# Gated cross-attention followed by a gated feed-forward layer with block quantisation

A Trainium2 kernel in raw Bass, and a series of changes to it. Each change is traced through the code, then its result is given.

The kernel works on pairs of batches. `ps_gate` holds 1,024 columns and fills `silu` of width I, so I is 1,024 and `CH`, which equals `PAIRS`, is 8. An attention phase (`step_a`) runs projections, scores, softmax, value product, latent normalisation and gated residual, while the feed-forward weights are quantised and transposed beside it. A feed-forward phase (`step_b`) then quantises the normalised `x2`, runs gate, up and down matmuls and stores `y`. TensorE, ScalarE, VectorE, GpSimd and the sync queue each run their own software-pipelined instruction stream. They share double-buffered SBUF tensors, and the first three also share one PSUM tensor of eight banks, whose views are reused between steps and phases, and counting semaphores are what order the engines.

## The inputs

The reference program's inputs, by name, type and shape:

~~~text
x: float32 [16, 128, 256]
ctx_2048: float32 [16, 128, 256]
g_xattn: float32 [1]
g_ffn: float32 [1]
L0_xattn_theta_w: float32 [64, 128]
L0_xattn_theta_b: float32 [64]
L0_xattn_phi_w: float32 [64, 128]
L0_xattn_phi_b: float32 [64]
L0_xattn_g_w: float32 [64, 128]
L0_xattn_g_b: float32 [64]
L0_xattn_ln_gamma: float32 [64, 256]
L0_xattn_ln_beta: float32 [64, 256]
L0_xattn_out_w: float32 [128, 64]
L0_xattn_out_b: float32 [128]
L0_ffn_w_gate: float32 [1024, 256]
L0_ffn_w_up: float32 [1024, 256]
L0_ffn_w_down: float32 [256, 1024]
~~~

## The kernel

This version passes the check below.

~~~python
import concourse.bass as bass
from concourse import mybir
from contextlib import ExitStack
def gated_cross_attention_mx_ffn(nc, x, ctx_in, g_xattn, g_ffn, theta_w, theta_b, phi_w, phi_b, g_w, g_b,
                                 ln_gamma, ln_beta, out_w, out_b, w_gate, w_up, w_down, y):
    F32, BF16, I32, FP8 = mybir.dt.float32, mybir.dt.bfloat16, mybir.dt.int32, mybir.dt.float8e4
    ALU, ACT, AX = mybir.AluOpType, mybir.ActivationFunctionType, mybir.AxisListType
    B, D, T = x.shape
    L = theta_w.shape[0]
    I = w_gate.shape[0]
    P = 128
    assert D == P and 2 * L == P and B % 2 == 0 and T == 2 * P
    PAIRS = B // 2
    HT = T // P
    EPS = 1e-5
    MXB = 32
    NB = T // MXB
    GRP = I // T
    CH = I // P
    assert CH == PAIRS
    EXPONENT = 0x7F800000
    TINY = 2.0 ** -120
    stack = ExitStack()
    with stack:
        def sb(name, shape, dt=F32):
            return stack.enter_context(nc.sbuf_tensor(name, shape, dt))
        def sem(name):
            return stack.enter_context(nc.semaphore(name))
        nat_tp = sb("nat_tp", [P, D])
        nat_g = sb("nat_g", [L, D])
        nat_ow = sb("nat_ow", [P, 2, L])
        bias_theta = sb("bias_theta", [P, 1])
        bias_phi = sb("bias_phi", [P, 1])
        bias_g = sb("bias_g", [P, L])
        bias_out = sb("bias_out", [P, 1])
        gamma = sb("gamma", [P, T])
        beta = sb("beta", [P, T])
        gates = sb("gates", [P, 2])
        tanh_g = sb("tanh_g", [P, 2])
        ident = sb("ident", [P, P])
        ident16 = sb("ident16", [P, P], BF16)
        avg = sb("avg", [P, P])
        neg_half = sb("neg_half", [P, B])
        eps = sb("eps", [P, B])
        neg_one = sb("neg_one", [P, B])
        projT = sb("projT", [P, 5 * L])
        thetaT, phiT, gT = projT[:, 0:L], projT[:, L:2 * L], projT[:, 2 * L:3 * L]
        outT = projT[:, 3 * L:5 * L]
        xin = [sb(f"xin{s}", [P, 2, T]) for s in range(2)]
        cin = [sb(f"cin{s}", [P, 2, T]) for s in range(2)]
        st1 = sb("st1", [P, 2, 6])
        mv1 = [sb(f"mv1_{s}", [P, 2, 2]) for s in range(2)]
        ve1 = [sb(f"ve1_{s}", [P, 2]) for s in range(2)]
        rstd1 = [sb(f"rstd1_{s}", [P, 2]) for s in range(2)]
        nmean1 = sb("nmean1", [P, 2])
        shift1 = [sb(f"shift1_{s}", [P, 2]) for s in range(2)]
        xn1 = [sb(f"xn1_{s}", [P, 2, T]) for s in range(2)]
        thph = sb("thph", [P, 2, T])
        gx = [sb(f"gx{s}", [P, 2, HT, L]) for s in range(2)]
        nmax = [sb(f"nmax{s}", [P, 2 * HT]) for s in range(2)]
        rsum = [sb(f"rsum{s}", [P, 2 * HT]) for s in range(2)]
        rinv = [sb(f"rinv{s}", [P, 2 * HT]) for s in range(2)]
        prob = [sb(f"prob{s}", [P, 2, HT, T]) for s in range(2)]
        probT = sb("probT", [P, 2, HT, T])
        st2 = sb("st2", [P, 6])
        mv2 = sb("mv2", [P, 2])
        lat_stat = sb("lat_stat", [P, 2])
        mom = [sb(f"mom{s}", [P, 2]) for s in range(2)]
        negvar = sb("negvar", [P, 1])
        ve2 = sb("ve2", [P, 1])
        rstd2 = sb("rstd2", [P, 1])
        lna = sb("lna", [P, T])
        lnb = sb("lnb", [P, T])
        hlat = sb("hlat", [P, T])
        gctx = sb("gctx", [P, 2, T])
        x2 = sb("x2", [P, B, T])
        st3 = sb("st3", [P, 2, 6])
        mv3_pair = sb("mv3_pair", [P, 2, 2])
        mv3 = sb("mv3", [P, B, 2])
        ve3 = sb("ve3", [P, B])
        rstd3 = sb("rstd3", [P, B])
        nmean3 = sb("nmean3", [P, B])
        shift3 = sb("shift3", [P, B])
        wraw = [sb(f"wraw{s}", [P, 3, T]) for s in range(2)]
        wamax = sb("wamax", [P, 3 * NB])
        wpow = sb("wpow", [P, 3 * NB])
        wscale = sb("wscale", [P, 3 * NB])
        wscale16 = [sb(f"wscale16_{s}", [P, 3 * NB], BF16) for s in range(2)]
        wrecip = [sb(f"wrecip{s}", [P, 3 * NB]) for s in range(2)]
        wy = [sb(f"wy{s}", [P, 3 * T]) for s in range(2)]
        wmagic = [sb(f"wmagic{s}", [P, 3 * T]) for s in range(2)]
        wt = sb("wt", [P, 3 * T])
        wq = [sb(f"wq{s}", [P, 3 * T]) for s in range(2)]
        wclip = sb("wclip", [P, 3, MXB, NB], BF16)
        wqb = sb("wqb", [P, 3, MXB, NB], BF16)
        wT = sb("wT", [P, 6, CH, P], BF16)
        XG, IG = 2, 2 * GRP
        NG = XG + IG
        raw = [sb(f"raw{s}", [P, NG * T]) for s in range(2)]
        amax = sb("amax", [P, NG * NB])
        apow = sb("apow", [P, NG * NB])
        ascale = sb("ascale", [P, NG * NB])
        ascale16 = sb("ascale16", [P, NG * NB], BF16)
        arecip = sb("arecip", [P, NG * NB])
        q8 = sb("q8", [P, NG * T], FP8)
        qclip = sb("qclip", [P, NG * T], BF16)
        quant = sb("quant", [P, NG, HT, P], BF16)
        xqT = [sb(f"xqT{s}", [P, 2, HT, P], BF16) for s in range(2)]
        silu = [sb(f"silu{s}", [P, I]) for s in range(2)]
        iqT = [sb(f"iqT{s}", [P, CH, P], BF16) for s in range(2)]
        yout = [sb(f"yout{s}", [P, 2, T]) for s in range(2)]
        ps = stack.enter_context(nc.psum_tensor("ps", [P, 8, 512], F32))
        ps_thph = ps[:, 0, :].rearrange("p (a t) -> p a t", a=2)
        ps_g = ps[:, 1, 0:T]
        ps_tx = ps[:, 6, 0:T]
        ps_sc = ps[:, 2:4, :].rearrange("p b (a s) -> p b a s", a=HT)
        ps_pT = ps[:, 4:6, :].rearrange("p b (a t) -> p b a t", a=HT)
        ps_mom = ps[:, 7, 0:2]
        ps_out = ps[:, 6:8, T:2 * T]
        ps_wT16 = [ps[:, 4 + m // 3, 320:512].bitcast(BF16)[:, (m % 3) * P:(m % 3 + 1) * P] for m in range(6)]
        ps_wT_all = ps[:, 4:6, 320:512].bitcast(BF16)
        ps_projT = ps[:, 4, 0:5 * L]
        ps_gate = ps[:, 2:4, :].rearrange("p b n -> p (b n)")
        ps_up = ps[:, 6:8, :].rearrange("p b n -> p (b n)")
        ps_iT = [ps[:, 4 + t, :].bitcast(BF16).rearrange("p (c n) -> p c n", n=P) for t in range(2)]
        ps_xT = ps[:, 0, 0:T].bitcast(BF16).rearrange("p (c n) -> p c n", n=P)
        ps_dn = ps[:, 1, :].rearrange("p (t h) -> p t h", t=2)
        proj_in, param_in, gate_in = sem("proj_in"), sem("param_in"), sem("gate_in")
        bias_in, bias_g_in = sem("bias_in"), sem("bias_g_in")
        x_in = [sem(f"x_in{s}") for s in range(2)]
        c_in = [sem(f"c_in{s}") for s in range(2)]
        w_in = [sem(f"w_in{s}") for s in range(2)]
        y_out = [sem(f"y_out{s}") for s in range(2)]
        zeroed, ident_ok, const_ok, projT_mm, projT_ok, tanh_ok = (
            sem("zeroed"), sem("ident_ok"), sem("const_ok"), sem("projT_mm"), sem("projT_ok"), sem("tanh_ok"))
        zeroed_avg, avg_ok = sem("zeroed_avg"), sem("avg_ok")
        N_PARAM = 5
        ln1_bn, ln1_mv, ln1_ve, ln1_rstd, xn1_ok = sem("ln1_bn"), sem("ln1_mv"), sem("ln1_ve"), sem("ln1_rstd"), sem("xn1_ok")
        ln1_nmean, ln1_shift = sem("ln1_nmean"), sem("ln1_shift")
        theta_mm, phi_mm, g_mm, thph_ok, g_ok = sem("theta_mm"), sem("phi_mm"), sem("g_mm"), sem("thph_ok"), sem("g_ok")
        score_mm, max_ok, exp_ok, rinv_ok, norm_ok = sem("score_mm"), sem("max_ok"), sem("exp_ok"), sem("rinv_ok"), sem("norm_ok")
        probT_mm, probT_ok, pv_mm = sem("probT_mm"), sem("probT_ok"), sem("pv_mm")
        tx_bn, tx_mv, tx_stat, mom_mm, mom_ok, negvar_ok = (
            sem("tx_bn"), sem("tx_mv"), sem("tx_stat"), sem("mom_mm"), sem("mom_ok"), sem("negvar_ok"))
        tx_ve, tx_rstd, lna_ok, lnb_ok, hlat_ok, out_mm = (
            sem("tx_ve"), sem("tx_rstd"), sem("lna_ok"), sem("lnb_ok"), sem("hlat_ok"), sem("out_mm"))
        gctx_ok, x2pre_ok, x2_ok, ln3_bn, ln3_mv = sem("gctx_ok"), sem("x2pre_ok"), sem("x2_ok"), sem("ln3_bn"), sem("ln3_mv")
        w_amax, w_pow, w_scale, w_recip, w_y, w_exp, w_magic = (
            sem("w_amax"), sem("w_pow"), sem("w_scale"), sem("w_recip"), sem("w_y"), sem("w_exp"), sem("w_magic"))
        w_t, w_q, w_clip, w_qb, wT_mm, wT_ok = sem("w_t"), sem("w_q"), sem("w_clip"), sem("w_qb"), sem("wT_mm"), sem("wT_ok")
        ln3_aggr = sem("ln3_aggr")
        ln3_ve, ln3_rstd, ln3_nmean, ln3_shift = sem("ln3_ve"), sem("ln3_rstd"), sem("ln3_nmean"), sem("ln3_shift")
        xn3_ok = sem("xn3_ok")
        q_amax, q_pow, q_scale, q_recip, q_q8, q_clip, q_ok = (
            sem("q_amax"), sem("q_pow"), sem("q_scale"), sem("q_recip"), sem("q_q8"), sem("q_clip"), sem("q_ok"))
        xqT_mm, xqT_ok = sem("xqT_mm"), sem("xqT_ok")
        gate_mm, up_mm, silu_ok, inter_ok = sem("gate_mm"), sem("up_mm"), sem("silu_ok"), sem("inter_ok")
        iqT_mm, iqT_ok = sem("iqT_mm"), sem("iqT_ok")
        down_mm, y_ok = sem("down_mm"), sem("y_ok")
        class Pair:
            def __init__(self, j, s):
                self.j, self.s, self.k = j, s, 2 * j + s
            def shift(self, n):
                q = self.s + n
                return Pair(self.j + q // 2, q % 2)
            def exists(self):
                return not isinstance(self.k, int) or 0 <= self.k < PAIRS
            def later_than(self, n):
                return not isinstance(self.k, int) or self.k > n
            def up_to(self, n):
                return min(self.k + n + 1, PAIRS) if isinstance(self.k, int) else self.k + n + 1
            def at(self, n, size):
                return slice(n, n + size) if isinstance(n, int) else bass.ds(n, size)
            def one(self):
                return self.at(self.k, 1)
            def half(self):
                return self.at(self.j, 1)
            def batches(self):
                return self.at(2 * self.k, 2)
            def batch(self, b):
                return self.at(2 * self.k + b, 1)
        def each_step(eng, body, first, last, first_loop, loops):
            for n in range(first, first_loop):
                body(Pair(n // 2, n % 2))
            start = Pair(first_loop // 2, first_loop % 2)
            with eng.Fori(start.j, start.j + loops) as j:
                body(Pair(j, start.s))
                body(Pair(j, start.s).shift(1))
            for n in range(first_loop + 2 * loops, last + 1):
                body(Pair(n // 2, n % 2))
        LOOP = dict(first_loop=3, loops=(PAIRS - 4) // 2)
        A_STEPS = dict(first=0, last=PAIRS + 1, **LOOP)
        def both_phases(eng, step_a, step_b):
            each_step(eng, step_a, first=0, last=PAIRS - 1, **LOOP)
            for n in range(2):
                step_a(Pair(PAIRS // 2, n))
                step_b(Pair(0, 0).shift(n - 1))
            each_step(eng, step_b, first=1, last=PAIRS + 1, **LOOP)
        EARLY = PAIRS - 2
        block = stack.enter_context(nc.Block())
        @block.sync
        def _(sp):
            def load_x(q):
                if q.later_than(1):
                    sp.wait_ge(xn1_ok, q.k - 1)
                    sp.wait_ge(x2pre_ok, q.k - 1)
                sp.dma_start(xin[q.s][:], x[q.batches()].rearrange("b d t -> d b t")).then_inc(x_in[q.s], 16)
            def load_ctx(q):
                if q.later_than(1):
                    sp.wait_ge(theta_mm, q.k - 1)
                sp.dma_start(cin[q.s][:], ctx_in[q.batches()].rearrange("b d t -> d b t")).then_inc(c_in[q.s], 16)
            def load_weights(q):
                if q.later_than(1):
                    sp.wait_ge(w_y, q.k - 1)
                for n, w in enumerate((w_gate, w_up)):
                    sp.dma_start(wraw[q.s][:, n, :],
                                 w.rearrange("(c p) h -> p c h", p=P)[:, q.one(), :]).then_inc(w_in[q.s], 16)
                sp.dma_start(wraw[q.s][:, 2, :],
                             w_down[q.s * P:(q.s + 1) * P, :].rearrange("p (c f) -> p c f", f=T)[:, q.half(), :])\
                  .then_inc(w_in[q.s], 16)
            def load(q):
                load_weights(q)
                load_x(q)
                load_ctx(q)
            load_x(Pair(0, 0))
            sp.dma_start(nat_tp[0:L, :], theta_w).then_inc(proj_in, 16)
            sp.dma_start(nat_g[:], g_w).then_inc(proj_in, 16)
            load_ctx(Pair(0, 0))
            load_weights(Pair(0, 0))
            load(Pair(0, 1))
            each_step(sp, load, first=2, last=PAIRS - 1, first_loop=2, loops=(PAIRS - 2) // 2)
            def store(q):
                sp.wait_ge(y_ok, q.k + 1)
                sp.dma_start(y[q.batches()].rearrange("b d t -> d b t"), yout[q.s][:]).then_inc(y_out[q.s], 16)
            each_step(sp, store, first=0, last=PAIRS - 1, first_loop=0, loops=PAIRS // 2)
            for s in range(2):
                sp.wait_ge(y_out[s], 16 * (PAIRS // 2))
        @block.gpsimd
        def _(pool):
            g = nc.gpsimd
            g.memset(ident[:], 0.0).then_inc(zeroed, 1)
            g.memset(ident16[:], 0.0).then_inc(zeroed, 1)
            pool.wait_ge(zeroed, 2)
            for m in (ident, ident16):
                g.affine_select(out=m[:], in_=m[:], compare_op=ALU.not_equal, fill=1.0, base=0,
                                pattern=[[-1, P]], channel_multiplier=1).then_inc(ident_ok, 1)
            g.memset(neg_half[:], -0.5).then_inc(const_ok, 1)
            g.memset(eps[:], EPS).then_inc(const_ok, 1)
            g.memset(neg_one[:], -1.0).then_inc(const_ok, 1)
            pool.wait_ge(const_ok, 3)
            for n, gate in enumerate((g_xattn, g_ffn)):
                pool.dma_start(gates[:, n:n + 1], gate.partition_broadcast(P)).then_inc(gate_in, 16)
            halves = [slice(0, L), slice(L, P)]
            for half in halves:
                pool.dma_start(bias_theta[half, :], theta_b.unsqueeze(1)).then_inc(bias_in, 16)
                pool.dma_start(bias_phi[half, :], phi_b.unsqueeze(1)).then_inc(bias_in, 16)
            def rstd_x(q):
                pool.wait_ge(ln1_mv, q.k + 1)
                g.tensor_tensor(nmean1[:], mv1[q.s][:, :, 0], neg_one[:, 0:2], ALU.mult).then_inc(ln1_nmean, 1)
                g.tensor_tensor(ve1[q.s][:], mv1[q.s][:, :, 1], eps[:, 0:2], ALU.add).then_inc(ln1_ve, 1)
                pool.wait_ge(ln1_ve, q.k + 1)
                g.tensor_tensor(rstd1[q.s][:], ve1[q.s][:], neg_half[:, 0:2], ALU.pow).then_inc(ln1_rstd, 1)
                pool.wait_ge(ln1_nmean, q.k + 1)
                pool.wait_ge(ln1_rstd, q.k + 1)
                g.tensor_tensor(shift1[q.s][:], nmean1[:], rstd1[q.s][:], ALU.mult).then_inc(ln1_shift, 1)
            def rstd_latent(q):
                pool.wait_ge(negvar_ok, q.k + 1)
                g.tensor_tensor(ve2[:], eps[:, 0:1], negvar[:], ALU.subtract).then_inc(tx_ve, 1)
                pool.wait_ge(tx_ve, q.k + 1)
                g.tensor_tensor(rstd2[:], ve2[:], neg_half[:, 0:1], ALU.pow).then_inc(tx_rstd, 1)
            def gated_residual(q):
                g.tensor_scalar(gctx[:], cin[q.s][:], bias_out[:], tanh_g[:, 0:1], ALU.add, ALU.mult).then_inc(gctx_ok, 1)
                pool.wait_ge(gctx_ok, q.k + 1)
                g.tensor_tensor(x2[:, q.batches(), :], gctx[:], xin[q.s][:], ALU.add).then_inc(x2pre_ok, 1)
            def scale_weights(q):
                pool.wait_ge(w_recip, q.k + 1)
                if q.later_than(1):
                    pool.wait_ge(w_magic, q.k - 1)
                g.tensor_tensor(wy[q.s][:].rearrange("p (n w) -> p n w", w=MXB),
                                wraw[q.s][:].rearrange("p m (n w) -> p (m n) w", w=MXB),
                                wrecip[q.s][:].unsqueeze(2).broadcast_to([P, 3 * NB, MXB]), ALU.mult).then_inc(w_y, 1)
            def round_weights(q):
                pool.wait_ge(w_magic, q.k + 1)
                g.tensor_tensor(wt[:], wy[q.s][:], wmagic[q.s][:], ALU.add).then_inc(w_t, 1)
                pool.wait_ge(w_t, q.k + 1)
                if q.later_than(1):
                    pool.wait_ge(w_clip, q.k - 1)
                g.tensor_tensor(wq[q.s][:], wt[:], wmagic[q.s][:], ALU.subtract).then_inc(w_q, 1)
            def step(q):
                if q.exists():
                    pool.wait_ge(c_in[q.s], 16 * (q.j + 1))
                    pool.wait_ge(x_in[q.s], 16 * (q.j + 1))
                if q.shift(-2).exists():
                    rstd_latent(q.shift(-2))
                if q.shift(1).exists():
                    rstd_x(q.shift(1))
                if q.exists():
                    round_weights(q)
                    gated_residual(q)
                if q.shift(1).exists():
                    scale_weights(q.shift(1))
                if isinstance(q.k, int) and q.k == PAIRS - 1:
                    rstd_x2(1, slice(0, EARLY))
            def rstd_x2(n, pairs):
                pool.wait_ge(ln3_mv, pairs.stop)
                at = slice(2 * pairs.start, 2 * pairs.stop)
                g.tensor_tensor(nmean3[:, at], mv3[:, at, 0], neg_one[:, at], ALU.mult).then_inc(ln3_nmean, 1)
                g.tensor_tensor(ve3[:, at], mv3[:, at, 1], eps[:, at], ALU.add).then_inc(ln3_ve, 1)
                pool.wait_ge(ln3_ve, n)
                g.tensor_tensor(rstd3[:, at], ve3[:, at], neg_half[:, at], ALU.pow).then_inc(ln3_rstd, 1)
                pool.wait_ge(ln3_nmean, n)
                pool.wait_ge(ln3_rstd, n)
                g.tensor_tensor(shift3[:, at], nmean3[:, at], rstd3[:, at], ALU.mult).then_inc(ln3_shift, 1)
            rstd_x(Pair(0, 0))
            pool.dma_start(bias_g[:], g_b.partition_broadcast(P)).then_inc(bias_g_in, 16)
            pool.dma_start(bias_out[:], out_b.unsqueeze(1)).then_inc(param_in, 16)
            scale_weights(Pair(0, 0))
            for half in halves:
                pool.dma_start(gamma[half, :], ln_gamma).then_inc(param_in, 16)
                pool.dma_start(beta[half, :], ln_beta).then_inc(param_in, 16)
            pool.wait_ge(param_in, 16 * N_PARAM)
            pool.wait_ge(tanh_ok, 1)
            each_step(pool, step, **A_STEPS)
            rstd_x2(2, slice(EARLY, PAIRS))
        @block.scalar
        def _(act):
            s = nc.scalar
            act.dma_start(nat_tp[L:P, :], phi_w).then_inc(proj_in, 16)
            act.dma_start(nat_ow[:], out_w.unsqueeze(1).broadcast_to([P, 2, L])).then_inc(proj_in, 16)
            act.wait_ge(projT_mm, 1)
            s.activation(projT[:], ps_projT, ACT.Copy).then_inc(projT_ok, 1)
            def probT_out(q):
                act.wait_ge(probT_mm, q.k + 1)
                if q.later_than(0):
                    act.wait_ge(pv_mm, q.k)
                s.activation(probT[:], ps_pT, ACT.Copy).then_inc(probT_ok, 1)
            def theta_phi_out(q):
                act.wait_ge(phi_mm, q.k + 1)
                if q.later_than(0):
                    act.wait_ge(score_mm, q.k)
                s.activation(thph[:, 0, :], ps_thph[:, 0, :], ACT.Identity, bias=bias_theta[:])
                s.activation(thph[:, 1, :], ps_thph[:, 1, :], ACT.Identity, bias=bias_phi[:]).then_inc(thph_ok, 1)
            def latent_relu(q):
                act.wait_ge(lnb_ok, q.k + 1)
                if q.later_than(0):
                    act.wait_ge(out_mm, q.k)
                s.activation(hlat[:], lnb[:], ACT.Relu).then_inc(hlat_ok, 1)
            def weights_out(q):
                act.wait_ge(wT_mm, q.k + 1)
                s.activation(wT[:, :, q.one(), :].rearrange("p (b r) c n -> p b r (c n)", b=2),
                             ps_wT_all.rearrange("p b (r n) -> p b r n", n=P), ACT.Copy).then_inc(wT_ok, 1)
            def exps(q):
                act.wait_ge(max_ok, q.k + 1)
                if q.later_than(1):
                    act.wait_ge(probT_mm, q.k - 1)
                for b in range(2):
                    for t in range(HT):
                        c = b * HT + t
                        last = s.activation(prob[q.s][:, b, t, :], ps_sc[:, b, t, :], ACT.Exp, bias=nmax[q.s][:, c:c + 1],
                                            accum_out=rsum[q.s][:, c:c + 1])
                last.then_inc(exp_ok, 1)
            def apply_x(q):
                act.wait_ge(ln1_shift, q.k + 1)
                if q.later_than(1):
                    act.wait_ge(g_mm, q.k - 1)
                for b in range(2):
                    last = s.activation(xn1[q.s][:, b, :], xin[q.s][:, b, :], ACT.Identity,
                                        bias=shift1[q.s][:, b:b + 1], scale=rstd1[q.s][:, b:b + 1])
                last.then_inc(xn1_ok, 1)
            def normalise(q):
                act.wait_ge(rinv_ok, q.k + 1)
                for b in range(2):
                    for t in range(HT):
                        c = b * HT + t
                        last = s.activation(prob[q.s][:, b, t, :], prob[q.s][:, b, t, :], ACT.Copy,
                                            scale=rinv[q.s][:, c:c + 1])
                last.then_inc(norm_ok, 1)
            def step_a(q):
                if q.exists():
                    theta_phi_out(q)
                if q.shift(-2).exists():
                    latent_relu(q.shift(-2))
                if q.shift(-1).exists():
                    probT_out(q.shift(-1))
                if q.exists():
                    exps(q)
                if q.shift(1).exists():
                    apply_x(q.shift(1))
                if q.shift(-2).exists():
                    weights_out(q.shift(-2))
                if q.exists():
                    normalise(q)
            def silu_out(q, t):
                act.wait_ge(gate_mm, 2 * q.k + t + 1)
                if q.later_than(0):
                    act.wait_ge(inter_ok, 2 * q.k + t - 1)
                s.activation(silu[t][:], ps_gate, ACT.Silu).then_inc(silu_ok, 1)
            def inner_out(q, t):
                act.wait_ge(iqT_mm, 2 * q.k + t + 1)
                if q.later_than(0):
                    act.wait_ge(down_mm, q.k)
                s.activation(iqT[t][:], ps_iT[t], ACT.Copy).then_inc(iqT_ok, 1)
            def tokens_out(q):
                act.wait_ge(xqT_mm, q.k + 1)
                if q.later_than(1):
                    act.wait_ge(up_mm, 2 * q.k - 2)
                s.activation(xqT[q.s][:].rearrange("p t h n -> p (t h) n"), ps_xT, ACT.Copy).then_inc(xqT_ok, 1)
            def apply_x2(q):
                act.wait_ge(ln3_shift, 1 if isinstance(q.k, int) and q.k < EARLY else 2)
                if q.later_than(1):
                    act.wait_ge(q_q8, q.k - 1)
                for b in range(2):
                    last = s.activation(raw[q.s][:, b * T:(b + 1) * T], x2[:, q.batch(b), :].rearrange("p b t -> p (b t)"),
                                        ACT.Identity, bias=shift3[:, q.batch(b)], scale=rstd3[:, q.batch(b)])
                last.then_inc(xn3_ok, 1)
            def step_b(q):
                if q.shift(1).exists():
                    apply_x2(q.shift(1))
                if q.exists():
                    tokens_out(q)
                    silu_out(q, 0)
                if q.shift(-2).exists():
                    inner_out(q.shift(-2), 0)
                    inner_out(q.shift(-2), 1)
                if q.exists():
                    silu_out(q, 1)
            apply_x(Pair(0, 0))
            act.wait_ge(gate_in, 32)
            s.activation(tanh_g[:], gates[:], ACT.Tanh).then_inc(tanh_ok, 1)
            act.wait_ge(bias_in, 64)
            both_phases(act, step_a, step_b)
        @block.vector
        def _(dve):
            v = nc.vector
            v.memset(avg[:], 0.0).then_inc(zeroed_avg, 1)
            dve.wait_ge(zeroed_avg, 1)
            v.memset(avg[0:L, 0:L], 1.0 / L)
            v.memset(avg[L:P, L:P], 1.0 / L).then_inc(avg_ok, 1)
            def g_out(q):
                dve.wait_ge(g_mm, q.k + 1)
                if q.later_than(1):
                    dve.wait_ge(pv_mm, q.k - 1)
                v.tensor_tensor(gx[q.s][:].rearrange("p b h l -> p (b h) l"), ps_g.rearrange("p (n l) -> p n l", l=L),
                                bias_g[:].unsqueeze(1).broadcast_to([P, 2 * HT, L]), ALU.add).then_inc(g_ok, 1)
            def row_max(q):
                dve.wait_ge(score_mm, q.k + 1)
                v.tensor_reduce(nmax[q.s][:], ps_sc.rearrange("p b a s -> p (b a) s"), AX.X, ALU.max,
                                negate=True).then_inc(max_ok, 1)
            def inverse_power(out, power):
                return v.tensor_scalar(out.bitcast(I32), power.bitcast(I32), -1.0, float(254 << 23), ALU.mult, ALU.add)
            def row_sum_inverse(q):
                dve.wait_ge(exp_ok, q.k + 1)
                if q.later_than(1):
                    dve.wait_ge(norm_ok, q.k - 1)
                v.reciprocal(rinv[q.s][:], rsum[q.s][:]).then_inc(rinv_ok, 1)
            def before_scores(x_q, w, l, g):
                if x_q.exists():
                    if x_q.later_than(0):
                        dve.wait_ge(ln1_mv, x_q.k)
                    dve.wait_ge(x_in[x_q.s], 16 * (x_q.j + 1))
                    for b in range(2):
                        last = v.bn_stats(st1[:, b, :], xin[x_q.s][:, b, :])
                    last.then_inc(ln1_bn, 1)
                if l.exists():
                    m = mom[l.s]
                    dve.wait_ge(mom_mm, l.k + 1)
                    v.tensor_copy(m[:], ps_mom).then_inc(mom_ok, 1)
                if w.exists():
                    magic = wmagic[w.s][:]
                    dve.wait_ge(w_y, w.k + 1)
                    if w.later_than(1):
                        dve.wait_ge(w_q, w.k - 1)
                    v.tensor_scalar(magic.bitcast(I32), wy[w.s][:].bitcast(I32), EXPONENT, None, ALU.bitwise_and)\
                     .then_inc(w_exp, 1)
                if x_q.exists():
                    dve.wait_ge(ln1_bn, x_q.k + 1)
                if l.exists():
                    dve.wait_ge(mom_ok, l.k + 1)
                    v.tensor_scalar(negvar[:], m[:, 0:1], m[:, 0:1], m[:, 1:2], ALU.mult, ALU.subtract)\
                     .then_inc(negvar_ok, 1)
                if x_q.exists():
                    for b in range(2):
                        last = v.bn_aggr(mv1[x_q.s][:, b, :], st1[:, b, :])
                    last.then_inc(ln1_mv, 1)
                if w.exists():
                    dve.wait_ge(w_exp, w.k + 1)
                    v.tensor_scalar(magic, magic, 1.0, 1.5 * 2.0 ** 22, ALU.max, ALU.mult).then_inc(w_magic, 1)
                if l.exists():
                    v.scalar_tensor_tensor(lna[:], ps_tx, m[:, 0:1], gamma[:], ALU.subtract, ALU.mult).then_inc(lna_ok, 1)
                if g.exists():
                    g_out(g)
                if l.exists():
                    dve.wait_ge(lna_ok, l.k + 1)
                    dve.wait_ge(tx_rstd, l.k + 1)
                    if l.later_than(0):
                        dve.wait_ge(hlat_ok, l.k)
                    v.scalar_tensor_tensor(lnb[:], lna[:], rstd2[:], beta[:], ALU.mult, ALU.add).then_inc(lnb_ok, 1)
            def after_scores(g, f, w, l, r):
                if g.exists():
                    row_max(g)
                if r.exists():
                    pair = x2[:, r.batches(), :]
                    dve.wait_ge(out_mm, r.k + 1)
                    dve.wait_ge(x2pre_ok, r.k + 1)
                    v.scalar_tensor_tensor(pair, ps_out, tanh_g[:, 0:1], pair, ALU.mult, ALU.add).then_inc(x2_ok, 1)
                if f.exists():
                    dve.wait_ge(w_q, f.k + 1)
                    v.tensor_scalar(wclip[:].rearrange("p m w n -> p w m n"),
                                    wq[f.s][:].rearrange("p (m n w) -> p w m n", m=3, w=MXB), 6.0, -6.0,
                                    ALU.min, ALU.max).then_inc(w_clip, 1)
                if r.exists():
                    dve.wait_ge(x2_ok, r.k + 1)
                if w.exists():
                    dve.wait_ge(w_in[w.s], 48 * (w.j + 1))
                    v.tensor_reduce(wamax[:], wraw[w.s][:].rearrange("p m (n w) -> p (m n) w", w=MXB), AX.X, ALU.max,
                                    apply_absolute_value=True).then_inc(w_amax, 1)
                if f.exists():
                    dve.wait_ge(w_clip, f.k + 1)
                    if f.later_than(0):
                        dve.wait_ge(wT_mm, f.k)
                    v.tensor_tensor(wqb[:], wclip[:],
                                    wscale16[f.s][:].rearrange("p (m n) -> p m n", m=3).unsqueeze(2)
                                    .broadcast_to([P, 3, MXB, NB]), ALU.mult).then_inc(w_qb, 1)
                if w.exists():
                    dve.wait_ge(w_amax, w.k + 1)
                    v.tensor_scalar(wpow[:].bitcast(I32), wamax[:].bitcast(I32), EXPONENT, None, ALU.bitwise_and)\
                     .then_inc(w_pow, 1)
                if r.exists():
                    for b in range(2):
                        last = v.bn_stats(st3[:, b, :], x2[:, r.batch(b), :].rearrange("p b t -> p (b t)"))
                    last.then_inc(ln3_bn, 1)
                if g.exists():
                    row_sum_inverse(g)
                if w.exists():
                    dve.wait_ge(w_pow, w.k + 1)
                    v.tensor_scalar(wscale[:], wpow[:], TINY, 0.25, ALU.max, ALU.mult).then_inc(w_scale, 1)
                if l.exists():
                    dve.wait_ge(pv_mm, l.k + 1)
                    v.bn_stats(st2[:], ps_tx).then_inc(tx_bn, 1)
                if r.exists():
                    dve.wait_ge(ln3_bn, r.k + 1)
                if w.exists():
                    dve.wait_ge(w_scale, w.k + 1)
                    if w.later_than(1):
                        dve.wait_ge(w_y, w.k - 1)
                    inverse_power(wrecip[w.s][:], wscale[:]).then_inc(w_recip, 1)
                if r.exists():
                    for b in range(2):
                        last = v.bn_aggr(mv3_pair[:, b, :], st3[:, b, :])
                    last.then_inc(ln3_aggr, 1)
                if l.exists():
                    dve.wait_ge(tx_bn, l.k + 1)
                if w.exists():
                    v.tensor_scalar(wscale16[w.s][:], wpow[:], TINY, 0.25, ALU.max, ALU.mult)
                if l.exists():
                    v.bn_aggr(mv2[:], st2[:]).then_inc(tx_mv, 1)
                if r.exists():
                    dve.wait_ge(ln3_aggr, r.k + 1)
                    v.tensor_copy(mv3[:, r.batches(), :], mv3_pair[:]).then_inc(ln3_mv, 1)
                if l.exists():
                    dve.wait_ge(tx_mv, l.k + 1)
                    v.tensor_copy(lat_stat[:, 0:1], mv2[:, 0:1])
                    v.scalar_tensor_tensor(lat_stat[:, 1:2], mv2[:, 0:1], mv2[:, 0:1], mv2[:, 1:2], ALU.mult, ALU.add)\
                     .then_inc(tx_stat, 1)
            def step_a(q):
                before_scores(q.shift(1), q, q.shift(-2), q)
                after_scores(q, q.shift(-1), q.shift(1), q.shift(-1), q.shift(-2))
            def inner(q, t):
                dve.wait_ge(silu_ok, 2 * q.k + t + 1)
                dve.wait_ge(up_mm, 2 * q.k + t + 1)
                at = XG * T + t * I
                v.tensor_tensor(raw[q.s][:, at:at + I], silu[t][:], ps_up, ALU.mult).then_inc(inter_ok, 1)
            def final(q):
                dve.wait_ge(down_mm, q.k + 1)
                if q.later_than(1):
                    dve.wait_ge(y_out[q.s], 16 * q.j)
                v.scalar_tensor_tensor(yout[q.s][:], ps_dn, tanh_g[:, 1:2], x2[:, q.batches(), :], ALU.mult, ALU.add)\
                 .then_inc(y_ok, 1)
            def quantise(n, x_q, mm_q, i_q, f_q):
                g0 = 0 if x_q.exists() else XG
                g1 = NG if i_q.exists() else XG
                if g1 > g0:
                    g_, nb = g1 - g0, (g1 - g0) * NB
                    blk, el = slice(g0 * NB, g1 * NB), slice(g0 * T, g1 * T)
                    src = raw[n.s][:, el].rearrange("p (n w) -> p n w", w=MXB)
                    if x_q.exists():
                        dve.wait_ge(xn3_ok, x_q.k + 1)
                    if i_q.exists():
                        dve.wait_ge(inter_ok, 2 * i_q.k + 2)
                    v.tensor_reduce(amax[:, blk], src, AX.X, ALU.max, apply_absolute_value=True).then_inc(q_amax, 1)
                    dve.wait_ge(q_amax, n.k + 1)
                    v.tensor_scalar(apow[:, blk].bitcast(I32), amax[:, blk].bitcast(I32), EXPONENT, None,
                                    ALU.bitwise_and).then_inc(q_pow, 1)
                    dve.wait_ge(q_pow, n.k + 1)
                    v.tensor_scalar(ascale[:, blk], apow[:, blk], TINY, 16.0, ALU.max, ALU.mult).then_inc(q_scale, 1)
                    dve.wait_ge(q_scale, n.k + 1)
                    inverse_power(arecip[:, blk], ascale[:, blk]).then_inc(q_recip, 1)
                    dve.wait_ge(q_recip, n.k + 1)
                    v.tensor_scalar(ascale16[:, blk], apow[:, blk], TINY, 16.0, ALU.max, ALU.mult)
                    v.tensor_tensor(q8[:, el].rearrange("p (n w) -> p n w", w=MXB), src,
                                    arecip[:, blk].unsqueeze(2).broadcast_to([P, nb, MXB]), ALU.mult,
                                    saturate=False).then_inc(q_q8, 1)
                    dve.wait_ge(q_q8, n.k + 1)
                if mm_q.exists():
                    inner(mm_q, 0)
                if g1 > g0:
                    v.tensor_scalar(qclip[:, el].rearrange("p (g w n) -> p g n w", g=g_, w=MXB),
                                    q8[:, el].rearrange("p (g n w) -> p g n w", g=g_, w=MXB), 7.5 / 64, -7.5 / 64,
                                    ALU.min, ALU.max).then_inc(q_clip, 1)
                if f_q.exists():
                    final(f_q)
                if mm_q.exists():
                    inner(mm_q, 1)
                if g1 > g0:
                    dve.wait_ge(q_clip, n.k + 1)
                    if i_q.later_than(0) and i_q.exists():
                        dve.wait_ge(iqT_mm, 2 * i_q.k)
                    if x_q.later_than(0) and x_q.exists():
                        dve.wait_ge(xqT_mm, x_q.k)
                    v.tensor_tensor(quant[:, g0:g1].rearrange("p g h n -> p g (h n)").rearrange("p g (w n) -> p g w n", w=MXB),
                                    qclip[:, el].rearrange("p (g w n) -> p g w n", g=g_, w=MXB),
                                    ascale16[:, blk].rearrange("p (g n) -> p g n", g=g_).unsqueeze(2)
                                    .broadcast_to([P, g_, MXB, NB]), ALU.mult).then_inc(q_ok, 1)
            def step_b(q):
                quantise(q.shift(1), q.shift(1), q, q.shift(-1), q.shift(-2))
            none = Pair(-1, 0)
            before_scores(Pair(0, 0), none, none, none)
            after_scores(none, none, Pair(0, 0), none, none)
            dve.wait_ge(bias_g_in, 16)
            dve.wait_ge(param_in, 16 * N_PARAM)
            dve.wait_ge(tanh_ok, 1)
            both_phases(dve, step_a, step_b)
        @block.tensor
        def _(pe):
            t_ = nc.tensor
            pe.wait_ge(ident_ok, 2)
            pe.wait_ge(proj_in, 16 * 4)
            t_.transpose(ps_projT[:, 0:2 * L], nat_tp[:], ident[:])
            t_.transpose(ps_projT[:, 2 * L:3 * L], nat_g[:], ident[0:L, 0:L])
            t_.transpose(ps_projT[:, 3 * L:5 * L], nat_ow[:].rearrange("p a l -> p (a l)"), ident[:]).then_inc(projT_mm, 1)
            pe.wait_ge(projT_ok, 1)
            pe.wait_ge(avg_ok, 1)
            half = [slice(0, L), slice(L, P)]
            def theta(q):
                pe.wait_ge(c_in[q.s], 16 * (q.j + 1))
                if q.later_than(0):
                    pe.wait_ge(thph_ok, q.k)
                for b in range(2):
                    last = t_.matmul(ps_thph[half[b], 0, :], thetaT, cin[q.s][:, b, :], start=True, stop=True)
                last.then_inc(theta_mm, 1)
            def phi_g(q):
                pe.wait_ge(xn1_ok, q.k + 1)
                for b in range(2):
                    last = t_.matmul(ps_thph[half[b], 1, :], phiT, xn1[q.s][:, b, :], start=True, stop=True)
                last.then_inc(phi_mm, 1)
                if q.later_than(0):
                    pe.wait_ge(g_ok, q.k)
                for b in range(2):
                    for h in range(HT):
                        n = b * HT + h
                        last = t_.matmul(ps_g[:, n * L:(n + 1) * L], xn1[q.s][:, b, h * P:(h + 1) * P], gT,
                                         start=True, stop=True)
                last.then_inc(g_mm, 1)
            def scores(q):
                pe.wait_ge(thph_ok, q.k + 1)
                if q.later_than(0):
                    pe.wait_ge(exp_ok, q.k)
                for t in range(HT):
                    for b in range(2):
                        last = t_.matmul(ps_sc[:, b, t, :], thph[half[b], 0, t * P:(t + 1) * P], thph[half[b], 1, :],
                                         start=True, stop=True)
                last.then_inc(score_mm, 1)
            def prob_transpose(q):
                pe.wait_ge(norm_ok, q.k + 1)
                if q.later_than(1):
                    pe.wait_ge(wT_ok, q.k - 1)
                elif q.later_than(0):
                    pe.wait_ge(probT_ok, q.k)
                for b in range(2):
                    for t in range(HT):
                        for h in range(HT):
                            last = t_.transpose(ps_pT[:, b, h, t * P:(t + 1) * P], prob[q.s][:, b, t, h * P:(h + 1) * P],
                                                ident[:])
                last.then_inc(probT_mm, 1)
            def values(q):
                pe.wait_ge(probT_ok, q.k + 1)
                pe.wait_ge(g_ok, q.k + 1)
                if q.later_than(0):
                    pe.wait_ge(x2_ok, q.k)
                for b in range(2):
                    for h in range(HT):
                        last = t_.matmul(ps_tx[half[b], :], gx[q.s][:, b, h, :], probT[:, b, h, :],
                                         start=(h == 0), stop=(h == HT - 1))
                last.then_inc(pv_mm, 1)
            def moments(q):
                pe.wait_ge(tx_stat, q.k + 1)
                t_.matmul(ps_mom, avg[:], lat_stat[:], start=True, stop=True).then_inc(mom_mm, 1)
            def out_proj(q):
                pe.wait_ge(hlat_ok, q.k + 1)
                if q.later_than(0):
                    pe.wait_ge(x2_ok, q.k)
                for b in range(2):
                    last = t_.matmul(ps_out[:, b, :], outT[half[b], :], hlat[half[b], :], start=True, stop=True)
                last.then_inc(out_mm, 1)
            def weights_transpose(q):
                pe.wait_ge(w_qb, q.k + 1)
                pe.wait_ge(probT_ok, q.up_to(1))
                for m in range(3):
                    for h in range(2):
                        src = wqb[:, m, h * MXB // 2:(h + 1) * MXB // 2, :].rearrange("p w n -> p (w n)")
                        last = t_.transpose(ps_wT16[2 * m + h], src, ident16[:])
                last.then_inc(wT_mm, 1)
            def step_a(q):
                if q.exists():
                    theta(q)
                    phi_g(q)
                if q.shift(-2).exists():
                    moments(q.shift(-2))
                if q.exists():
                    scores(q)
                if q.shift(-2).exists():
                    out_proj(q.shift(-2))
                if q.shift(-1).exists():
                    prob_transpose(q.shift(-1))
                    values(q.shift(-1))
                if q.shift(-2).exists():
                    weights_transpose(q.shift(-2))
            def tokens_transpose(q):
                pe.wait_ge(q_ok, q.k + 1)
                if q.later_than(0):
                    pe.wait_ge(xqT_ok, q.k)
                else:
                    pe.wait_ge(thph_ok, PAIRS)
                for b in range(2):
                    for h in range(HT):
                        last = t_.transpose(ps_xT[:, b * HT + h, :], quant[:, b, h, :], ident16[:])
                last.then_inc(xqT_mm, 1)
            def project(q, t, row, dst, done):
                for n in range(2):
                    for h in range(HT):
                        last = t_.matmul(dst[:, n * 512:(n + 1) * 512], xqT[q.s][:, t, h, :],
                                         wT[:, row + h, n * 4:(n + 1) * 4, :], start=(h == 0), stop=(h == HT - 1))
                last.then_inc(done, 1)
            def gate(q, t):
                pe.wait_ge(xqT_ok, q.k + 1)
                if t or q.later_than(0):
                    pe.wait_ge(silu_ok, 2 * q.k + t)
                else:
                    pe.wait_ge(wT_ok, CH)
                    pe.wait_ge(exp_ok, PAIRS)
                project(q, t, 0, ps_gate, gate_mm)
            def up(q, t):
                if t or q.later_than(0):
                    pe.wait_ge(inter_ok, 2 * q.k + t)
                else:
                    pe.wait_ge(x2_ok, PAIRS)
                project(q, t, 2, ps_up, up_mm)
            def inner_transpose(q, t):
                pe.wait_ge(q_ok, q.k + 3)
                if q.later_than(0):
                    pe.wait_ge(iqT_ok, 2 * q.k)
                for c in range(CH):
                    last = t_.transpose(ps_iT[t][:, c, :], quant[:, XG + t * GRP + c // HT, c % HT, :], ident16[:])
                last.then_inc(iqT_mm, 1)
            def down(q):
                if q.later_than(0):
                    pe.wait_ge(y_ok, q.k)
                else:
                    pe.wait_ge(g_ok, PAIRS)
                for t in range(2):
                    pe.wait_ge(iqT_ok, 2 * q.k + t + 1)
                    for c in range(CH):
                        g, h = c // 2, c % 2
                        last = t_.matmul(ps_dn[:, t, :], iqT[t][:, c, :], wT[:, 4 + h, 2 * g:2 * g + 2, :],
                                         start=(c == 0), stop=(c == CH - 1))
                last.then_inc(down_mm, 1)
            def step_b(q):
                if q.exists():
                    tokens_transpose(q)
                    gate(q, 0)
                    up(q, 0)
                if q.shift(-2).exists():
                    inner_transpose(q.shift(-2), 0)
                    inner_transpose(q.shift(-2), 1)
                if q.exists():
                    gate(q, 1)
                if q.shift(-2).exists():
                    down(q.shift(-2))
                if q.exists():
                    up(q, 1)
            both_phases(pe, step_a, step_b)
_INS = ["x", "ctx_2048", "g_xattn", "g_ffn", "L0_xattn_theta_w", "L0_xattn_theta_b", "L0_xattn_phi_w", "L0_xattn_phi_b",
        "L0_xattn_g_w", "L0_xattn_g_b", "L0_xattn_ln_gamma", "L0_xattn_ln_beta", "L0_xattn_out_w", "L0_xattn_out_b",
        "L0_ffn_w_gate", "L0_ffn_w_up", "L0_ffn_w_down"]
def kernel(**inputs):
    import numpy as _np
    import concourse.bacc as _bacc
    from concourse import mybir as _mybir
    from concourse.bass_utils import run_bass_kernel_spmd as _run
    nc = _bacc.Bacc("TRN2", target_bir_lowering=False, num_devices=1)
    arrays, args = {}, []
    for name in _INS:
        a = _np.ascontiguousarray(inputs[name])
        arrays[f"in_{name}_dram"] = a
        args.append(nc.dram_tensor(f"in_{name}_dram", a.shape, _mybir.dt.from_np(a.dtype), kind="ExternalInput").ap())
    out = nc.dram_tensor("out_0_dram", inputs["x"].shape, _mybir.dt.float32, kind="ExternalOutput").ap()
    gated_cross_attention_mx_ffn(nc, *args, out)
    r = _run(nc, [arrays], core_ids=[0])
    return r.results[0]["out_0_dram"]
~~~

## The check

Each version is built for the chip and then run in the instruction-level simulator with its race detector on. The run must end, and the outputs must be finite and agree with the reference within bounds. A version can fail by a data race (a PSUM bank conflict among them), a semaphore race, a deadlock, NaN or inf, wrong values, a read of memory that it has not written, or a refusal by the build. The simulator fills memory that was never written with NaN and refuses most reads of bytes that still belong to an earlier tile.

## Change 1, to the kernel above

~~~diff
--- before.py
+++ after.py
@@ -685,8 +685,10 @@
             def values(q):
                 pe.wait_ge(probT_ok, q.k + 1)
                 pe.wait_ge(g_ok, q.k + 1)
-                if q.later_than(0):
-                    pe.wait_ge(x2_ok, q.k)
+                if q.later_than(1):
+                    pe.wait_ge(x2_ok, q.k - 1)
+                elif q.later_than(0):
+                    pe.wait_ge(lna_ok, q.k)
                 for b in range(2):
                     for h in range(HT):
                         last = t_.matmul(ps_tx[half[b], :], gx[q.s][:, b, h, :], probT[:, b, h, :],
~~~

The change relaxes the wait in `values` from `x2_ok` at `q.k` to `x2_ok` at `q.k - 1`, with a `lna_ok` wait for pair 1. Two things are to be checked: whether the previous pair's last read of `ps_tx` is ordered before `values` overwrites it, and whether the writes to `ps_tx` are safe beside the previous pair's read of `ps_out` in bank 6.

`ps_tx` is bank 6, columns 0 to 255, and its last reader is the VectorE operation that increments `lna_ok`. In TensorE's `step_a` for pair 2, `out_proj` of pair 0 comes before `values` of pair 1 and waits for `hlat_ok` at 1. `latent_relu` waits for `lnb_ok`, and `lnb` is issued after `dve.wait_ge(lna_ok, l.k + 1)`. Pair 1 also waits for `lna_ok` at 1 itself. The old `ps_tx` is read before it is overwritten.

`ps_out = ps[:, 6:8, T:2 * T]` also lies in bank 6, columns 256 to 511. VectorE's step for pair 2 increments `lna_ok`, then `lnb_ok`, runs `row_max`, and only then reads `ps_out` for pair 0 and increments `x2_ok`. `values` of pair 1 waits for `probT_ok` at 2, `g_ok` at 2 and `lna_ok` at 1. None of these follows that read.

TensorE can therefore write bank 6, partitions 0 to 63, while VectorE reads partitions 0 to 127 of it. The Trainium skill's page "PSUM — Partial Sum Buffer" states that two engines on one bank and quadrant collide even at disjoint columns, so this is a data race.

Verdict: it fails with a data race.

Result: the version failed with a data race.

~~~text
PsumBankConflict: PSUM bank conflict (core 0): PE WRITE(ps) and the earlier DVE READ(ps) both use PSUM bank 6, partitions 0-31, and nothing orders them: the earlier instruction is DVE instruction #59 and engine PE is only synchronized with DVE instructions through #57. Two engines may not access one 2048-byte PSUM bank within the same 32-partition quadrant at the same time, reads included and whether or not their bytes overlap (here partitions 0-127 on DVE and 0-63 on PE): the bank is one single-ported RAM per partition and the hardware does not arbitrate. On trn2 the NEFF runs to completion and NRT reports TRAINIUM_NC_ERROR_TYPE_PSUM_COLLISION (NRT_EXEC_COMPLETED_WITH_ERR, code 1004), a colliding read can return corrupted data and a colliding Activation or DVE write is mostly dropped; measured for every pairing of a PE write, an Activation read or write and a DVE read or write in one block, clean across quadrants and across banks. Order the two with a semaphore wait, or put them on different banks. (neuron-cc's scheduler fences such pairs, in a pass concourse does not run; Tile serializes the accesses to each PSUM bank.)
[cut]
~~~

## Change 2, to the kernel above

~~~diff
--- before.py
+++ after.py
@@ -111,20 +111,20 @@
         yout = [sb(f"yout{s}", [P, 2, T]) for s in range(2)]
         ps = stack.enter_context(nc.psum_tensor("ps", [P, 8, 512], F32))
         ps_thph = ps[:, 0, :].rearrange("p (a t) -> p a t", a=2)
-        ps_g = ps[:, 1, 0:T]
+        ps_g = ps[:, 7, 0:T]
         ps_tx = ps[:, 6, 0:T]
         ps_sc = ps[:, 2:4, :].rearrange("p b (a s) -> p b a s", a=HT)
         ps_pT = ps[:, 4:6, :].rearrange("p b (a t) -> p b a t", a=HT)
-        ps_mom = ps[:, 7, 0:2]
-        ps_out = ps[:, 6:8, T:2 * T]
+        ps_mom = ps[:, 1, 0:2]
+        ps_out = ps[:, 1:7:5, T:2 * T]
         ps_wT16 = [ps[:, 4 + m // 3, 320:512].bitcast(BF16)[:, (m % 3) * P:(m % 3 + 1) * P] for m in range(6)]
         ps_wT_all = ps[:, 4:6, 320:512].bitcast(BF16)
         ps_projT = ps[:, 4, 0:5 * L]
-        ps_gate = ps[:, 2:4, :].rearrange("p b n -> p (b n)")
-        ps_up = ps[:, 6:8, :].rearrange("p b n -> p (b n)")
+        ps_gate = ps[:, 0:2, :].rearrange("p b n -> p (b n)")
+        ps_up = ps[:, 2:4, :].rearrange("p b n -> p (b n)")
         ps_iT = [ps[:, 4 + t, :].bitcast(BF16).rearrange("p (c n) -> p c n", n=P) for t in range(2)]
-        ps_xT = ps[:, 0, 0:T].bitcast(BF16).rearrange("p (c n) -> p c n", n=P)
-        ps_dn = ps[:, 1, :].rearrange("p (t h) -> p t h", t=2)
+        ps_xT = ps[:, 7, 0:T].bitcast(BF16).rearrange("p (c n) -> p c n", n=P)
+        ps_dn = ps[:, 6, :].rearrange("p (t h) -> p t h", t=2)
         proj_in, param_in, gate_in = sem("proj_in"), sem("param_in"), sem("gate_in")
         bias_in, bias_g_in = sem("bias_in"), sem("bias_g_in")
         x_in = [sem(f"x_in{s}") for s in range(2)]
@@ -730,7 +730,7 @@
                 if q.later_than(0):
                     pe.wait_ge(xqT_ok, q.k)
                 else:
-                    pe.wait_ge(thph_ok, PAIRS)
+                    pe.wait_ge(g_ok, PAIRS)
                 for b in range(2):
                     for h in range(HT):
                         last = t_.transpose(ps_xT[:, b * HT + h, :], quant[:, b, h, :], ident16[:])
@@ -747,18 +747,20 @@
                     pe.wait_ge(silu_ok, 2 * q.k + t)
                 else:
                     pe.wait_ge(wT_ok, CH)
-                    pe.wait_ge(exp_ok, PAIRS)
+                    pe.wait_ge(x2_ok, PAIRS)
                 project(q, t, 0, ps_gate, gate_mm)
             def up(q, t):
                 if t or q.later_than(0):
                     pe.wait_ge(inter_ok, 2 * q.k + t)
                 else:
-                    pe.wait_ge(x2_ok, PAIRS)
+                    pe.wait_ge(exp_ok, PAIRS)
                 project(q, t, 2, ps_up, up_mm)
             def inner_transpose(q, t):
                 pe.wait_ge(q_ok, q.k + 3)
                 if q.later_than(0):
                     pe.wait_ge(iqT_ok, 2 * q.k)
+                else:
+                    pe.wait_ge(x2_ok, PAIRS)
                 for c in range(CH):
                     last = t_.transpose(ps_iT[t][:, c, :], quant[:, XG + t * GRP + c // HT, c % HT, :], ident16[:])
                 last.then_inc(iqT_mm, 1)
@@ -766,7 +768,7 @@
                 if q.later_than(0):
                     pe.wait_ge(y_ok, q.k)
                 else:
-                    pe.wait_ge(g_ok, PAIRS)
+                    pe.wait_ge(lna_ok, PAIRS)
                 for t in range(2):
                     pe.wait_ge(iqT_ok, 2 * q.k + t + 1)
                     for c in range(CH):
~~~

The change moves seven PSUM views to other banks and changes the waits before the first feed-forward writes to match. Two things are to be checked: whether `ps_mom` and `ps_out`, now both in bank 1, keep their writes and reads ordered across pairs, and whether each first write through `ps_gate`, `ps_up`, `ps_xT` and `ps_dn` follows the last attention-phase read of its banks.

Bank 1 holds `ps_mom` in columns 0 and 1 and, through `ps[:, 1:7:5, T:2 * T]`, half of `ps_out` in columns 256 to 511. Before `moments` of pair k, TensorE has issued `values` of pair k, which waits for `x2_ok` at k, so the previous `ps_out` is read. `out_proj` of pair k waits for `hlat_ok` at k+1; that follows `lnb_ok`, whose producer comes after VectorE's waits on `mom_ok` and `lna_ok` at k+1. The reads of `ps_mom` and `ps_tx` precede both bank writes.

With eight pairs, `ps_xT` enters bank 7, where only `ps_g` lived, after `g_ok` at 8. `ps_gate` takes banks 0 and 1: `scores` of pair 7 already waited for `thph_ok` at 8, and `gate` waits for `x2_ok` at 8. `ps_up` takes banks 2 and 3 after `exp_ok` at 8, and `exps` itself waits for `row_max`. `ps_dn` takes bank 6 after `lna_ok` at 8, behind `gate`'s `x2_ok`. Each write follows the last read of its banks.

Verdict: it passes the check.

Result: the version passed the check.

## Change 3, to the kernel above

~~~diff
--- before.py
+++ after.py
@@ -747,18 +747,20 @@
                     pe.wait_ge(silu_ok, 2 * q.k + t)
                 else:
                     pe.wait_ge(wT_ok, CH)
-                    pe.wait_ge(exp_ok, PAIRS)
+                    pe.wait_ge(x2_ok, PAIRS)
                 project(q, t, 0, ps_gate, gate_mm)
             def up(q, t):
                 if t or q.later_than(0):
                     pe.wait_ge(inter_ok, 2 * q.k + t)
                 else:
-                    pe.wait_ge(x2_ok, PAIRS)
+                    pe.wait_ge(exp_ok, PAIRS)
                 project(q, t, 2, ps_up, up_mm)
             def inner_transpose(q, t):
                 pe.wait_ge(q_ok, q.k + 3)
                 if q.later_than(0):
                     pe.wait_ge(iqT_ok, 2 * q.k)
+                else:
+                    pe.wait_ge(x2_ok, PAIRS)
                 for c in range(CH):
                     last = t_.transpose(ps_iT[t][:, c, :], quant[:, XG + t * GRP + c // HT, c % HT, :], ident16[:])
                 last.then_inc(iqT_mm, 1)
@@ -766,7 +768,7 @@
                 if q.later_than(0):
                     pe.wait_ge(y_ok, q.k)
                 else:
-                    pe.wait_ge(g_ok, PAIRS)
+                    pe.wait_ge(lna_ok, PAIRS)
                 for t in range(2):
                     pe.wait_ge(iqT_ok, 2 * q.k + t + 1)
                     for c in range(CH):
~~~

The change makes the first `gate` wait on `x2_ok`, the first `up` on `exp_ok` and the first `down` on `lna_ok`, and adds an `x2_ok` wait to the first `inner_transpose`. Two things are to be checked: whether the first write to `ps_gate` follows the last read of `ps_sc` by `exps`, and whether the first write to `ps_dn` follows the last read of `ps_g` by `g_out`.

`ps_gate` and `ps_sc` share banks 2 and 3. The first `gate` waits for `wT_ok` at 8 and `x2_ok` at 8. Earlier on TensorE, `prob_transpose` of pair 7 waited for `norm_ok` at 8; `normalise` waits for `rinv_ok` at 8, and `row_sum_inverse` for `exp_ok` at 8. `exps` in turn waits for `max_ok`, so both readers of `ps_sc` finish before the write.

`ps_dn` and `ps_g` share bank 1. The first `down` waits for `lna_ok` at 8, and TensorE had already passed `pe.wait_ge(g_ok, q.k + 1)` in `values` of pair 7, which is 8. The last `g_out` precedes the write.

`ps_up` shares banks 6 and 7 with `ps_out`, and the first `up` names only `exp_ok`. `gate` stands before it in `step_b`, and its `x2_ok` at 8 follows the last read of `ps_out`. The Trainium skill's page "TensorE: Matmul & The Clock Gate" says MATMULs start in program order, so `up` is covered. The count is reachable, because `out_proj` of pair 7 is issued before that `step_b`.

Verdict: it passes the check.

Result: the version passed the check.
